# A change to a kernel

A Trainium2 kernel in Tile for eight cores. Each change is traced through the code before it is run; then its result is given, and at the end why.

## The inputs

From the reference program:

~~~python
kernel_name = 'mk_conv_preact_d2_conv_nchw512_r2_0f2770'
~~~

The reference program's inputs, by name, type and shape, before any split over the cores:

~~~text
x: bfloat16 [2, 256, 32, 32]
L0_conv_norm_w: bfloat16 [256]
L0_conv_norm_b: bfloat16 [256]
L0_conv_in_proj_w: bfloat16 [1024, 256]
L0_conv_conv_w: bfloat16 [512, 1, 4]
L0_conv_conv_b: bfloat16 [512]
L0_conv_x_proj_w: bfloat16 [48, 512]
L0_conv_dt_proj_w: bfloat16 [512, 16]
L0_conv_dt_proj_b: bfloat16 [512]
L0_conv_A_log: bfloat16 [512, 16]
L0_conv_D: bfloat16 [512]
L0_conv_out_proj_w: bfloat16 [256, 512]
L1_conv_qkv_w: bfloat16 [768, 256]
L1_conv_dw_w: bfloat16 [768, 1, 5, 5]
L1_conv_pw_w: bfloat16 [96, 8, 8]
L1_conv_proj_w: bfloat16 [256, 512]
L1_conv_bn_gamma: bfloat16 [256]
L1_conv_bn_beta: bfloat16 [256]
L1_conv_bn_mean: bfloat16 [256]
L1_conv_bn_var: bfloat16 [256]
~~~

## The kernel

This version passes the check below.

~~~python
import numpy as np
import ml_dtypes
import concourse.bass as bass
from concourse import mybir
from concourse.libnrt import PhysicalAddress, logical_to_physical_core_id
from concourse.replica_groups import get_dma_mask_from_physical
F32 = mybir.dt.float32
BF16 = mybir.dt.bfloat16
ACT = mybir.ActivationFunctionType
ALU = mybir.AluOpType
GROUP = ("core_b", "hbm")
TOKENS = 1024
FRONT = 512
SCAN = [(0, 512), (512, 384), (896, 128)]
BLOCKS = 16
SKEW = 6
DECAY = 2
POOL_PAIRS = [{1, 3}, {0, 2, 4}, {0, 1, 2, 3, 4}]
ENGINES = {mybir.EngineType.PE, mybir.EngineType.DVE, mybir.EngineType.Activation, mybir.EngineType.Pool}
def input_shard_spec():
    return {
        "x": ("core_a", None, None, None),
        "L0_conv_conv_w": (GROUP, None, None),
        "L0_conv_conv_b": (GROUP,),
        "L0_conv_x_proj_w": (None, GROUP),
        "L0_conv_dt_proj_w": (GROUP, None),
        "L0_conv_dt_proj_b": (GROUP,),
        "L0_conv_A_log": (GROUP, None),
        "L0_conv_D": (GROUP,),
        "L1_conv_qkv_w": (GROUP, None),
        "L1_conv_dw_w": (GROUP, None, None, None),
        "L1_conv_pw_w": (GROUP, None, None),
    }
def _tables():
    p = np.arange(128)
    ident = np.eye(128)
    gather = (np.arange(248)[None, :] == p[:, None] // 16 + 120).astype(np.float64)
    bd8 = (p[:, None] // 8 == p[None, :] // 8).astype(np.float64)
    hm = (p[:, None] // 8 == np.arange(16)[None, :]).astype(np.float64)
    center = np.concatenate([ident - 1 / 256, np.full((128, 128), -1 / 256)], axis=1)
    fold = (p[:, None] % 64 == np.arange(64)[None, :]).astype(np.float64)
    early = np.concatenate([ident, center, gather, bd8, hm, fold], axis=1).astype(ml_dtypes.bfloat16)
    k = np.arange(96)
    head, part, chan = k // 24, (k % 24) // 8, k % 8
    q = np.arange(128)
    late = []
    for m in range(2):
        for c in range(2):
            want = np.where(q < 64, *[(1, 2), (2, 0)][m])
            match = (4 * c + head[:, None] == (q[None, :] % 64) // 8) & (part[:, None] == want[None, :])
            late += [match, match & (chan[:, None] == q[None, :] % 8)]
    place = (head[:, None] == np.arange(32)[None, :] // 8) & (chan[:, None] == np.arange(32)[None, :] % 8)
    late = np.concatenate(late + [place], axis=1).astype(ml_dtypes.bfloat16)
    gm = (bd8 / 8192).astype(np.float32)
    rep = np.zeros((8, 128, 128))
    for core in range(8):
        mine = (p // 64 == core // 4)[:, None]
        rep[core] = mine * (p[:, None] % 16 == p[None, :] % 16)
    return early, late, gm, rep.astype(ml_dtypes.bfloat16)
def kernel(tc, ins, outs):
    nc = tc.nc
    early_np, late_np, gm_np, rep_np = _tables()
    tabs = {k: nc.inline_tensor(v, name=k + "_tab") for k, v in [("early", early_np), ("late", late_np), ("gm", gm_np), ("rep", rep_np)]}
    with (
        tc.sbuf_pool(name="per", bufs=1) as per,
        tc.sbuf_pool(name="work", bufs=2) as work,
        tc.psum_pool(name="ps", bufs=2) as psum,
    ):
        dtr = [per.tile([128, FRONT], F32, name=f"dtr{k}") for k in range(2)]
        bcr = [per.tile([128, 2 * FRONT], BF16, name=f"bcr{k}") for k in range(2)]
        last = len(SCAN) - 1
        yr = [per.tile([128, 8, n if k == last else n // 8], BF16, name=f"yr{k}") for k, (_, n) in enumerate(SCAN)]
        xs = [per.tile([128, 8, 2, n // 8], BF16, name=f"xs{k}") for k, (_, n) in enumerate(SCAN[:last])]
        x2g = [per.tile([128, 8, 2, 2, n // 8], BF16, name=f"x2g{k}") for k, (_, n) in enumerate(SCAN[:last])]
        stg = [per.tile([128, 8, 8], F32, name=f"stg{k}") for k in range(last)]
        x2r = per.tile([128, 8, 2, 128], BF16, name="x2r")
        attr = per.tile([128, 8, 128], BF16, name="attr")
        finr = per.tile([128, 2, 2, TOKENS], BF16, name="finr")
        landing = dict(dtr=dtr, bcr=bcr, yr=yr, xs=xs, x2g=x2g, stg=stg, x2r=x2r, attr=attr, finr=finr)
        received = [t[:] for t in dtr + bcr + yr + xs + x2g + stg + [x2r, attr, finr]]
        with tc.collective(replica_groups=[list(range(8))], shared_outs=received, sems=3 * len(SCAN) + 6) as cc:
            sems = list(cc.sems)
            def exchange(*pairs, **pattern):
                sem = sems.pop()
                inc = sum(cc.remote_dma_broadcast_einops(dst, src, remote_sem=sem, **pattern) for dst, src in pairs)
                cc.wait_inc(sem, inc, acquire=[dst for dst, _ in pairs])
            def collect(pieces):
                slots = [sems.pop() for _ in pieces]
                for arm in tc.SwitchCoreId([mybir.EngineType.Pool]):
                    first = arm.logical - arm.logical % 8
                    phys = [logical_to_physical_core_id(first + r, arm.node_id_4) for r in range(8)]
                    masks = [get_dma_mask_from_physical(p, phys[0]) for p in phys]
                    root = PhysicalAddress.from_phys(phys[0], node_id=arm.node_id_4)
                    me = arm.logical % 8
                    for (src, land), sem in zip(pieces, slots):
                        cc.remote_dma(land[:, 128 * me : 128 * me + 128], src, remote_sem=sem, pid=root.pnc, routing_id=root.rid, dma_engine_mask=masks[me])
                    if me == 0:
                        for (_, land), sem in zip(pieces, slots):
                            cc.wait_inc(sem, sum(m.bit_count() for m in masks), acquire=[land])
            with tc.manual_schedule(engines=ENGINES):
                _body(tc, nc, ins, outs[0], tabs, per, work, psum, exchange, collect, **landing)
def _body(tc, nc, ins, out, tabs, per, work, psum, exchange, collect, dtr, bcr, yr, xs, x2g, stg, x2r, attr, finr):
    V, S, G, T = nc.vector, nc.scalar, nc.gpsimd, nc.tensor
    def bank(tag, dtype=F32):
        width = 512 if dtype == F32 else 1024
        return psum.tile([128, width], dtype, name="b" + tag, tag=tag, bufs=1 if tag in "yz" else 2)
    xall = per.tile([128, 2, TOKENS], BF16, name="xall")
    xt = [xall[:, c, :] for c in range(2)]
    xsrc = ins["x"][0].rearrange("c h w -> c (h w)")
    nc.sync.dma_start(out=xt[0], in_=xsrc[0:128, :])
    S.dma_start(out=xt[1], in_=xsrc[128:256, :])
    early = per.tile([128, tabs["early"].shape[1]], BF16, name="early")
    nc.sync.dma_start(out=early[:], in_=tabs["early"][:, :])
    cuts = np.cumsum([0, 128, 256, 248, 128, 16, 64])
    ident, center, gath, bd8, hm, fold = [early[:, a:b] for a, b in zip(cuts[:-1], cuts[1:])]
    rows_a = per.tile([7, 128], BF16, name="rows_a")
    for k, name in enumerate(["norm_w", "norm_b"]):
        G.dma_start(out=rows_a[2 * k : 2 * k + 2, :], in_=ins["L0_conv_" + name][:].rearrange("(c p) -> c p", p=128))
    for k, name in enumerate(["conv_b", "dt_proj_b", "D"]):
        G.dma_start(out=rows_a[4 + k : 5 + k, :], in_=ins["L0_conv_" + name][:].unsqueeze(0))
    cw = per.tile([128, 4], BF16, name="cw")
    G.dma_start(out=cw[:], in_=ins["L0_conv_conv_w"][:, 0, :])
    gm = per.tile([128, 128], F32, name="gm")
    nc.sync.dma_start(out=gm[:], in_=tabs["gm"][:, :])
    pid = nc.sync.partition_id()
    wi = per.tile([128, 2, 256], BF16, name="wi")
    wi_src = ins["L0_conv_in_proj_w"][:, :].rearrange("(s q p) c -> q p s c", s=2, q=4)
    nc.sync.dma_start(out=wi[:], in_=wi_src[bass.ds(pid % 4, 1)].rearrange("a p s c -> (a p) s c"))
    wx = per.tile([48, 128], BF16, name="wx")
    nc.sync.dma_start(out=wx[:], in_=ins["L0_conv_x_proj_w"][:, :])
    rep = per.tile([128, 128], BF16, name="rep")
    nc.sync.dma_start(out=rep[:], in_=tabs["rep"][bass.ds(pid, 1), :, :].rearrange("a p c -> (a p) c"))
    wdt = per.tile([128, 16], BF16, name="wdt")
    nc.sync.dma_start(out=wdt[:], in_=ins["L0_conv_dt_proj_w"][:, :])
    alog = per.tile([16, 128], BF16, name="alog")
    nc.sync.dma_start(out=alog[:], in_=ins["L0_conv_A_log"][:, :].rearrange("(k d) n -> k (d n)", k=16))
    wo = per.tile([128, 2, 512], BF16, name="wo")
    nc.sync.dma_start(out=wo[:], in_=ins["L0_conv_out_proj_w"][:, :].rearrange("(c p) d -> p c d", p=128))
    late = per.tile([96, tabs["late"].shape[1]], BF16, name="late")
    nc.sync.dma_start(out=late[:], in_=tabs["late"][:, :])
    dwn = per.tile([96, 2, 25], BF16, name="dwn")
    pwn = per.tile([96, 2, 8], BF16, name="pwn")
    nc.sync.dma_start(out=dwn[:], in_=ins["L1_conv_dw_w"][:, 0, :, :].rearrange("(c p) a b -> p c (a b)", c=2))
    nc.sync.dma_start(out=pwn[:], in_=ins["L1_conv_pw_w"][:, :, :].rearrange("(c g) o i -> (g o) c i", c=2))
    wq = per.tile([96, 2, 256], BF16, name="wq")
    nc.sync.dma_start(out=wq[:], in_=ins["L1_conv_qkv_w"][:, :].rearrange("(c p) d -> p c d", p=96))
    rows_b = per.tile([8, 128], BF16, name="rows_b")
    for k, name in enumerate(["gamma", "beta", "mean", "var"]):
        nc.sync.dma_start(out=rows_b[2 * k : 2 * k + 2, :], in_=ins["L1_conv_bn_" + name][:].rearrange("(c p) -> c p", p=128))
    wp = per.tile([128, 2, 4, 2, 64], BF16, name="wp")
    for c in range(2):
        for g in range(2):
            nc.sync.dma_start(
                out=wp[:, c, :, 1 - g, :],
                in_=ins["L1_conv_proj_w"][128 * c : 128 * c + 128, 256 * g : 256 * g + 256].rearrange("p (j i) -> p j i", j=4))
    eps = per.tile([128, 1], F32, name="eps")
    V.memset(eps[:], 1e-5)
    tiny = per.tile([128, 1], F32, name="tiny")
    V.memset(tiny[:], 1e-15)
    half = per.tile([128, 8], F32, name="half")
    V.memset(half[:], -0.5)
    preload = per.tile([128, 1], F32, name="preload")
    euler = per.tile([128, 16], F32, name="euler")
    V.memset(euler[:], float(np.e))
    ones = per.tile([128, 1], BF16, name="ones")
    V.memset(ones[:], 1.0 / 256.0)
    blank = per.tile([128, 512], BF16, name="blank")
    V.memset(blank[:], 0.0)
    xin = per.tile([128, TOKENS + 4], BF16, name="xin")
    V.memset(xin[:, 0:4], 0.0)
    V.memset(finr[:, :, 0, :].bitcast(F32), 0.0)
    warm = per.tile([128, 2], F32, name="warm")
    S.activation(warm[:, 0:1], eps[:], ACT.Abs_reciprocal_sqrt, bias=eps[:])
    grp, grp_v, grp_s, grp_g = [e.snap(e.partition_id() // 4) for e in [T, V, S, G]]
    def heat(n, tag="z", width=512):
        t = bank(tag)
        for _ in range(n):
            T.matmul(t[:, 0:width], blank[:, 0:128], blank[:, 0:width], start=True, stop=True)
    def put(t, views):
        col = 0
        for v in views:
            rows, width = v.shape[0], v.free_size()
            T.transpose(t[0:width, col : col + rows], v, ident[0:rows, 0:rows])
            col += rows
    def inverse_std(dst, var, table):
        m = var.shape[0]
        if table:
            S.activation(dst, var, ACT.Abs_reciprocal_sqrt, bias=eps[0:m, :])
        else:
            V.tensor_scalar(var, var, 0.0, 1e-5, ALU.max, ALU.add)
            G.tensor_tensor(dst, var, half[0:m, 0 : var.free_size()], ALU.pow)
    def group_sum(g, stats, first, final):
        T.matmul(g[:, 0:4], gm[:], stats, start=first, stop=final)
    def group_scale(g, name):
        var = per.tile([128, 2], F32, name=name + "v")
        mean = per.tile([128, 2], F32, name=name + "m")
        V.tensor_copy(mean[:], g[:, 0:2])
        V.tensor_tensor(var[:], g[:, 0:2], mean[:], ALU.mult)
        V.tensor_tensor(var[:], g[:, 2:4], var[:], ALU.subtract)
        scale = per.tile([128, 2], F32, name=name + "s")
        inverse_std(scale[:], var[:], True)
        shift = per.tile([128, 2], F32, name=name + "t")
        return mean, scale, shift
    def group_shift(mean, scale, shift):
        V.scalar_tensor_tensor(shift[:], mean[:], -1.0, scale[:], ALU.mult, ALU.mult)
    def token_stats(src, sq, n):
        nb = n // 128
        st = bank("g")
        for w, pair in enumerate([src, sq]):
            for b in range(nb):
                for c in range(2):
                    T.matmul(st[:, nb * w + b : nb * w + b + 1], pair[c][:, 128 * b : 128 * b + 128], ones[:], start=(c == 0), stop=(c == 1))
        return st
    def token_scale(st, n, table, dst):
        m, nb = min(n, 128), max(n // 128, 1)
        var = work.tile([128, 4], F32, name="lnv")
        v = var[0:m, 0:nb]
        V.tensor_copy(v, st[0:m, 0:nb])
        yield
        V.tensor_tensor(v, v, v, ALU.mult)
        yield
        V.tensor_tensor(v, st[0:m, nb : 2 * nb], v, ALU.subtract)
        inverse_std(dst, v, table)
    def run(*steps):
        live = list(steps)
        while live:
            live = [g for g in live if next(g, live) is not live]
    def spread(cols, n):
        bc = bank("g")
        for b in range(n // 128):
            T.matmul(bc[:, 128 * b : 128 * b + 128], cols[:, b : b + 1].to_broadcast([128, 128]), ident, start=True, stop=True)
        return bc
    def centered(src, mats, n, tags):
        res = [bank(tag) for tag in tags]
        for o in range(2):
            for c in range(2):
                T.matmul(res[o][:, 0:n], mats(o, c), src[c], start=(c == 0), stop=(c == 1))
        return res
    img = [per.tile([128, 36, 36], BF16, name=f"img{m}") for m in range(2)]
    vT = per.tile([128, 8, 130], BF16, name="vT")
    taps = [per.tile([128, 25, 32], BF16, name=f"taps{m}") for m in range(2)]
    bnf = per.tile([128, 4, 2], F32, name="bnf")
    small = {}
    for m in range(2):
        G.memset(img[m][:], 0.0)
    G.memset(vT[:, :, 128:130], 1.0)
    G.memset(finr[:, :, 1, :].bitcast(F32), 0.0)
    heat(7)
    xg = [per.tile([128, TOKENS], BF16, name=f"xg{c}") for c in range(2)]
    xc = per.tile([128, TOKENS], BF16, name="xc")
    sz = per.tile([128, TOKENS], BF16, name="sz")
    st1 = per.tile([128, 5], F32, name="st1")
    for c in range(2):
        V.tensor_scalar(xg[c][:], xt[c], 1.0, 0.0, ALU.mult, ALU.add, accum_out=st1[:, c : c + 1])
        part = slice(0, TOKENS if c == 0 else TOKENS // 2)
        S.activation((xc if c == 0 else sz)[:, part], xt[c][:, part], ACT.Square, accum_out=st1[:, 2 + c : 3 + c])
    half_x = xt[1][:, TOKENS // 2 :]
    V.scalar_tensor_tensor(xin[:, 4 + TOKENS // 2 :], half_x, 1.0, half_x, ALU.mult, ALU.mult, accum_out=st1[:, 4:5])
    g = bank("g")
    group_sum(g, st1[:, 0:4], True, False)
    T.matmul(g[:, 3:4], gm[:], st1[:, 4:5], start=False, stop=True)
    m1, s1, _ = group_scale(g, "g1")
    heat(3)
    t = bank("y", BF16)
    put(t, [rows_a[:]])
    vec = per.tile([128, 7], F32, name="vec")
    vecb = per.tile([128, 7], BF16, name="vecb")
    S.copy(vecb[:], t[:, 0:7])
    S.copy(vec[:], t[:, 0:7])
    tw = bank("dt")
    for c in range(2):
        T.matmul(tw[:, 128 * c : 128 * c + 128], vecb[:, c : c + 1].to_broadcast([128, 128]), ident, start=True, stop=True)
    wrow = per.tile([128, 2, 128], BF16, name="wrow")
    S.copy(wrow[:].rearrange("p a b -> p (a b)"), tw[:, 0:256])
    cmat = per.tile([128, 2, 2, 128], BF16, name="cmat")
    for o in range(2):
        for c in range(2):
            G.tensor_tensor(cmat[:, o, c, :], wrow[:, o, :], center[:, 0:128] if o == c else center[:, 128:256], ALU.mult)
    bounds = per.tile([128, 2, 2], F32, name="bounds")
    G.tensor_scalar(bounds[:, 0, :], vec[:, 2:4], -1.0, -10.0, ALU.mult, ALU.add)
    G.tensor_scalar(bounds[:, 1, :], vec[:, 2:4], -1.0, 10.0, ALU.mult, ALU.add)
    wiT = per.tile([128, 4, 128], BF16, name="wiT")
    t = bank("y", BF16)
    put(t, [wi[:, s, 128 * c : 128 * c + 128] for s in range(2) for c in range(2)])
    S.copy(wiT[:].rearrange("p a b -> p (a b)"), t[:, 0:512])
    cdiag = per.tile([128, 5, 128], BF16, name="cdiag")
    cwf = per.tile([128, 4], F32, name="cwf")
    G.tensor_copy(cwf[:], cw[:])
    for k in range(4):
        G.tensor_scalar(cdiag[:, k, :], ident, cwf[:, k : k + 1], None, ALU.mult)
    bin_ = per.tile([128, 2], F32, name="bin")
    wxT = per.tile([128, 48], BF16, name="wxT")
    dtp = [per.tile([16, FRONT], F32, name=f"dtp{k}") for k in range(2)]
    bcp = [per.tile([16, 2, FRONT], BF16, name=f"bcp{k}") for k in range(2)]
    fr = [slice(FRONT * k, FRONT * k + FRONT) for k in range(2)]
    sq, pu, pz, st, bc, xl = {}, {}, {}, {}, {}, {}
    def apply_group(k):
        for c in range(2):
            V.tensor_scalar(xg[c][:, fr[k]], xt[c][:, fr[k]], m1[:, c : c + 1], s1[:, c : c + 1], ALU.subtract, ALU.mult)
        for c in range(2):
            V.tensor_scalar(xg[c][:, fr[k]], xg[c][:, fr[k]], 10.0, -10.0, ALU.min, ALU.max)
    def square(k):
        sq[k] = [work.tile([128, FRONT], BF16, name="sq", bufs=4) for _ in range(2)]
        for c in range(2):
            S.activation(sq[k][c][:], xg[c][:, fr[k]], ACT.Square)
    def stats(k):
        st[k] = token_stats([xg[c][:, fr[k]] for c in range(2)], [q[:] for q in sq[k]], FRONT)
    def normalize(k):
        xl[k] = []
        for o in range(2):
            v = work.tile([128, FRONT], BF16, name=f"xl{o}")
            xl[k].append(v)
            V.tensor_tensor(v[:], pu[k][o][:], rrow[k][:], ALU.mult)
            yield
            V.tensor_scalar(v[:], v[:], bounds[:, 0, o : o + 1], bounds[:, 1, o : o + 1], ALU.max, ALU.min)
            yield
    rrow = {}
    def row(k):
        bc = spread(invb[k], FRONT)
        rrow[k] = work.tile([128, FRONT], BF16, name="rrow")
        S.copy(rrow[k][:], bc[:])
    def in_proj(k, s):
        for c in range(2):
            T.matmul(pz[k][s][:], wiT[:, 2 * s + c, :], xl[k][c][:], start=(c == 0), stop=(c == 1))
    def causal_conv(k, tag):
        pc = bank(tag)
        for j in range(4):
            T.matmul(pc[:], cdiag[:, j, :], xin[:, 1 + fr[k].start + j : 1 + fr[k].stop + j], start=(j == 0), stop=(j == 3))
        return pc
    def x_proj(k):
        pd = [bank(tag) for tag in "yzg"]
        for w in range(3):
            T.matmul(pd[w][0:16, :], wxT[:, 16 * w : 16 * w + 16], xc[:, fr[k]], start=True, stop=True)
        return pd
    def send_front(k):
        exchange((dtr[k][:], dtp[k][:]), (bcr[k][:], bcp[k][:].rearrange("p a f -> p (a f)")), repeat="R p f -> S (R p) f")
    invb = [per.tile([128, 4], BF16, name=f"invb{k}") for k in range(2)]
    apply_group(0)
    square(0)
    apply_group(1)
    heat(3)
    stats(0)
    pu[0] = centered([xg[c][:, fr[0]] for c in range(2)], lambda o, c: cmat[:, o, c, :], FRONT, ["dx", "dx"])
    run(token_scale(st[0], FRONT, True, invb[0][:]))
    sq[1] = [work.tile([128, FRONT], BF16, name="sq", bufs=4) for _ in range(2)]
    for c in range(2):
        V.tensor_tensor(sq[1][c][:], xg[c][:, fr[1]], xg[c][:, fr[1]], ALU.mult)
    row(0)
    t = bank("y")
    for s in range(2):
        for c in range(2):
            T.matmul(t[:, s : s + 1], wiT[:, 2 * s + c, :], vecb[:, 2 + c : 3 + c], start=(c == 0), stop=(c == 1))
    V.tensor_copy(bin_[:], t[:, 0:2])
    t = bank("y", BF16)
    put(t, [wx[:]])
    V.tensor_copy(wxT[:], t[:, 0:48])
    stats(1)
    pu[1] = centered([xg[c][:, fr[1]] for c in range(2)], lambda o, c: cmat[:, o, c, :], FRONT, ["dt", "dt"])
    S.activation(warm[:, 1:2], rrow[0][:, 0:1], ACT.Silu)
    run(normalize(0), token_scale(st[1], FRONT, False, invb[1][:]))
    sel = per.tile([128, 128, 16], BF16, name="sel")
    G.tensor_copy(sel[:], ident.unsqueeze(2).to_broadcast([128, 128, 16]))
    wdr = per.tile([128, 8, 16], BF16, name="wdr")
    G.tensor_copy(wdr[:], wdt[:].unsqueeze(1).to_broadcast([128, 8, 16]))
    G.tensor_scalar(cdiag[:, 4, :], ident, vec[:, 6:7], None, ALU.mult)
    masked = [per.tile([96, 2, 16, 8], BF16, name=f"pwm{m}") for m in range(2)]
    tap_lhs = [[late[:, 256 * (2 * m + c) : 256 * (2 * m + c) + 256] for c in range(2)] for m in range(2)]
    for m in range(2):
        for c in range(2):
            G.tensor_tensor(masked[m][:, c], pwn[:, c].unsqueeze(1).to_broadcast([96, 16, 8]), tap_lhs[m][c][:, 0:128].rearrange("p (a b) -> p a b", b=8), ALU.mult)
    heat(2)
    pz[0] = [bank("dx") for _ in range(2)]
    in_proj(0, 0)
    V.tensor_scalar(xin[:, 4 : 4 + FRONT], pz[0][0][:], bin_[:, 0:1], None, ALU.add)
    in_proj(0, 1)
    row(1)
    pc = causal_conv(0, "y")
    S.activation(xc[:, fr[0]], pc[:], ACT.Silu, bias=vec[:, 4:5])
    run(normalize(1))
    pz[1] = [bank("dt") for _ in range(2)]
    pd = x_proj(0)
    S.copy(dtp[0][:], pd[0][0:16, :])
    V.tensor_copy(bcp[0][:, 0, :], pd[1][0:16, :])
    S.copy(bcp[0][:, 1, :], pd[2][0:16, :])
    send_front(0)
    in_proj(1, 0)
    V.tensor_scalar(xin[:, 4 + FRONT : 4 + 2 * FRONT], pz[1][0][:], bin_[:, 0:1], None, ALU.add)
    in_proj(1, 1)
    for k in range(2):
        S.activation(sz[:, fr[k]], pz[k][1][:], ACT.Silu, bias=bin_[:, 1:2])
    own = per.tile([128, 1], F32, name="own")
    V.tensor_reduce(own[:], rep[:, 0:16], mybir.AxisListType.X, ALU.add)
    t = bank("g", BF16)
    put(t, [wdr[:].rearrange("p a b -> p (a b)"), alog[:]])
    wdT = per.tile([128, 128], F32, name="wdT")
    V.tensor_scalar(wdT[:], t[:, 0:128], own[:], None, ALU.mult)
    nega = per.tile([128, 16], F32, name="nega")
    V.tensor_scalar(nega[:], t[:, 128:144], 82.5, None, ALU.min)
    G.tensor_tensor(nega[:], euler[:], nega[:], ALU.pow)
    G.tensor_scalar(nega[:], nega[:], -1.0, None, ALU.mult)
    pc = causal_conv(1, "z")
    S.activation(xc[:, fr[1]], pc[:], ACT.Silu, bias=vec[:, 4:5])
    S.activation(warm[:, 1:2], xc[:, TOKENS - 1 :], ACT.Softplus)
    for m in range(2):
        pt = bank("g")
        for c in range(2):
            T.matmul(pt[:, 0:32], masked[m][:, c].rearrange("p a b -> p (a b)"), late[:, 1024:1056], start=(c == 0), stop=(c == 1))
        for c in range(2):
            T.matmul(pt[:, 32:57], tap_lhs[m][c][:, 128:256], dwn[:, c, :], start=(c == 0), stop=(c == 1))
        small[m] = per.tile([128, 57], BF16, name=f"taps{m}s")
        V.tensor_copy(small[m][:], pt[:, 0:57])
    def make_taps(m):
        G.tensor_tensor(taps[m][:], small[m][:, 0:32].unsqueeze(1).to_broadcast([128, 25, 32]), small[m][:, 32:57].unsqueeze(2).to_broadcast([128, 25, 32]), ALU.mult)
    woT = per.tile([128, 4, 256], BF16, name="woT")
    wqT = per.tile([128, 2, 192], BF16, name="wqT")
    wqq = per.tile([128, 2, 128], BF16, name="wqq")
    wpT = per.tile([128, 4, 256], BF16, name="wpT")
    bns = per.tile([128, 2, 2], F32, name="bns")
    def late_weights():
        for dst, src in [(woT, lambda c, j: wo[:, c, 128 * j : 128 * j + 128]), (wpT, lambda c, j: wp[:, c, j].rearrange("p g i -> p (g i)"))]:
            for c in range(2):
                t = bank("g", BF16)
                put(t, [src(c, j) for j in range(4)])
                yield
                S.copy(dst[:, :, 128 * c : 128 * c + 128], t[:, 0:512].rearrange("p (j o) -> p j o", j=4))
        for c in range(2):
            t = bank("g", BF16)
            put(t, [wq[:, r, 128 * c : 128 * c + 128] for r in range(2)])
            yield
            src = t[:, 0:192].rearrange("p (h s i) -> p s h i", h=8, s=3)
            for s in range(2):
                S.copy(wqT[:, c, 64 * s : 64 * s + 64].rearrange("p (h i) -> p h i", h=8), src[:, s + 1])
                S.copy(wqq[:, c, 64 * s : 64 * s + 64].rearrange("p (h i) -> p h i", h=8), src[:, 2 - 2 * s])
        t = bank("g", BF16)
        put(t, [rows_b[:]])
        yield
        S.copy(bnf[:].rearrange("p a b -> p (a b)"), t[:, 0:8])
    dt = per.tile([128, TOKENS], BF16, name="dt")
    dtx = per.tile([128, TOKENS], BF16, name="dtx")
    brep = per.tile([128, TOKENS], BF16, name="brep")
    crep = per.tile([128, TOKENS], BF16, name="crep")
    def spread_bc(k):
        pr = [bank("g") for _ in range(2)]
        for w in range(2):
            T.matmul(pr[w][:], rep[:], bcr[k][:, w * FRONT : w * FRONT + FRONT], start=True, stop=True)
        return pr
    def steps_dt(k):
        pdt = bank("dt")
        T.matmul(pdt[:], wdT[:], dtr[k][:], start=True, stop=True)
        S.activation(dt[:, fr[k]], pdt[:], ACT.Softplus, bias=vec[:, 5:6])
    selw = sel[:].rearrange("p a b -> p (a b)")
    yg = per.tile([128, TOKENS], BF16, name="yg")
    x2 = per.tile([128, 2, TOKENS], BF16, name="x2")
    st2 = per.tile([128, len(SCAN), 4], F32, name="st2")
    oc = per.tile([128, 2, 128], BF16, name="oc")
    x2s = [per.tile([128, 2, 2, n // 8], BF16, name=f"x2s{k}") for k, (_, n) in enumerate(SCAN[:-1])]
    sts = [per.tile([128, 2, 4], F32, name=f"sts{k}") for k in range(len(SCAN) - 1)]
    last = len(SCAN) - 1
    def hold(n):
        for _ in range(1 if done_exp else 1 + n):
            yield
    def layer_tail(k):
        lo, n = SCAN[k]
        f = n // 8
        m = n if k == last else 2 * f
        po = bank("g")
        for c in range(2):
            for j in range(4):
                if k == last:
                    y = yr[k][:, bass.ds(grp * 4 + j, 1), :].rearrange("p a f -> p (a f)")
                else:
                    y = yr[k][:].rearrange("p (b j) f -> p b j f", b=2)[:, :, j, :]
                T.matmul(po[:, c * m : c * m + m], woT[:, j, 128 * c : 128 * c + 128], y, start=(j == 0), stop=(j == 3))
        yield from hold(1)
        V.tensor_scalar(oc[:, :, 0:m], po[:, 0 : 2 * m].rearrange("p (c f) -> p c f", c=2), 10.0, -10.0, ALU.min, ALU.max)
        yield from hold(3)
        q = work.tile([128, 2, 128], BF16, name="sq3")
        S.activation(q[:, :, 0:m], oc[:, :, 0:m], ACT.Square)
        yield
        st = bank("g")
        for w, src in enumerate([oc, q]):
            for c in range(2):
                T.matmul(st[0:m, w : w + 1], src[:, c, 0:m], ones[:], start=(c == 0), stop=(c == 1))
        mid = bank("g")
        for o in range(2):
            for c in range(2):
                T.matmul(mid[:, o * m : o * m + m], center[:, 0:128] if o == c else center[:, 128:256], oc[:, c, 0:m], start=(c == 0), stop=(c == 1))
        yield from hold(1)
        inv = work.tile([128, 1], BF16, name="lni")
        yield from token_scale(st, m, bool(done_exp), inv[0:m, :])
        yield from hold(3)
        bc = bank("g")
        T.matmul(bc[:, 0:m], inv[0:m, :].to_broadcast([m, 128]), ident[0:m, 0:m], start=True, stop=True)
        yield from hold(1)
        r = work.tile([128, 128], BF16, name="rrow2")
        S.copy(r[:, 0:m], bc[:, 0:m])
        if not done_exp:
            yield
        o2 = work.tile([128, 2, 128], BF16, name="o2")
        V.tensor_tensor(o2[:, :, 0:m], mid[:, 0 : 2 * m].rearrange("p (c f) -> p c f", c=2), r[:, 0:m].unsqueeze(1).to_broadcast([128, 2, m]), ALU.mult)
        if not done_exp:
            yield
        V.tensor_scalar(o2[:, :, 0:m], o2[:, :, 0:m], -10.0, None, ALU.max)
        pieces = []
        for c in range(2):
            if k == last:
                pieces.append((o2[:, c, 0:m], xt[c][:, lo : lo + n], x2[:, c, lo : lo + n], st2[:, k, c : c + 1], st2[:, k, 2 + c : 3 + c]))
            for b in range(2 if k < last else 0):
                pieces.append((o2[:, c, b * f : b * f + f], xs[k][:, 4 * b, c, :], x2s[k][:, b, c, :], sts[k][:, b, c : c + 1], sts[k][:, b, 2 + c : 3 + c]))
        for src, res, dst, acc, _ in pieces:
            V.scalar_tensor_tensor(dst, src, 10.0, res, ALU.min, ALU.add, accum_out=acc)
        yield "sums"
        yield from hold(2)
        for c, (_, _, dst, _, squares) in enumerate(pieces):
            q = work.tile([128, 128], BF16, name="sq2")
            if done_exp and (c or k < last):
                V.scalar_tensor_tensor(q[:, 0 : dst.free_size()], dst, 1.0, dst, ALU.mult, ALU.mult, accum_out=squares)
            else:
                S.activation(q[:, 0 : dst.free_size()], dst, ACT.Square, accum_out=squares)
        if k < last:
            flat = lambda t: t.rearrange("p b c f -> p (b c f)")
            exchange(
                (x2g[k][:].rearrange("p r b c f -> p r (b c f)"), flat(x2s[k][:])),
                (stg[k][:], sts[k][:].rearrange("p b x -> p (b x)")), repeat="R p f -> S p R f")
    def early_x2(k, g):
        return x2g[k][:, :, bass.ds(g, 1), :, :].rearrange("p r a c f -> p r (a c) f")
    blocks = [(k, i) for k in range(len(SCAN)) for i in range(BLOCKS)]
    pairs = {(k, j): per.tile([128, 2, SCAN[k][1]], BF16, name=f"h{k}_{j}") for k in range(2) for j in range(BLOCKS // 2)}
    for j in range(BLOCKS // 2):
        pairs[2, j] = pairs[0, j]
    hs = {(k, i): pairs[k, i // 2][:, i % 2, 0 : SCAN[k][1]] for k, i in blocks}
    py, left, aa, bs, us, ws = {}, {}, {}, {}, {}, {}
    spill = tc.dram_tile([128, TOKENS], BF16, name="spill")
    def spill_dtx(k):
        nc.sync.dma_start(out=spill[:, fr[k]], in_=dtx[:, fr[k]])
    def feed_b(k, i, direct=False):
        lo, n = SCAN[k]
        spread = k == 0 and i < 6
        pair = k, i - i % 2
        if i % 2 == 0:
            bs[pair] = work.tile([128, 2, 512], BF16, name="bb", bufs=SKEW // 2 + 2)
            if not direct:
                us[pair] = work.tile([128, 2, 512], BF16, name="u", bufs=3)
        b = bs[pair]
        if spread:
            p2 = bank("dx")
            T.matmul(p2[:, 0:n], selw[:, 128 * i : 128 * i + 128], dtx[:, lo : lo + n], start=True, stop=True)
            if direct:
                V.tensor_tensor(b[:, i % 2, 0:n], p2[:, 0:n], brep[:, lo : lo + n], ALU.mult)
                return
            S.copy(us[pair][:, i % 2, 0:n], p2[:, 0:n])
        else:
            nc.sync.dma_start(
                out=us[pair][:, i % 2, 0:n],
                in_=spill[8 * i : 8 * i + 8, lo : lo + n].unsqueeze(1).to_broadcast([8, 16, n]))
        if spread and i < 4:
            G.tensor_tensor(b[:, i % 2, 0:n], us[pair][:, i % 2, 0:n], brep[:, lo : lo + n], ALU.mult)
        elif i % 2:
            G.tensor_tensor(b[:, :, 0:n], us.pop(pair)[:, :, 0:n], brep[:, lo : lo + n].unsqueeze(1).to_broadcast([128, 2, n]), ALU.mult)
    def feed_a(k, i):
        lo, n = SCAN[k]
        p1 = bank("dt")
        T.matmul(p1[:, 0:n], selw[:, 128 * i : 128 * i + 128], dt[:, lo : lo + n], start=True, stop=True)
        a = work.tile([128, 512], F32, name="a", bufs=SKEW - DECAY + 2)
        S.activation(a[:, 0:n], p1[:, 0:n], ACT.Exp, scale=nega[:, i : i + 1])
        aa[k, i] = a
    def scan(k, i):
        n = SCAN[k][1]
        a, b = aa[k, i], bs[k, i - i % 2][:, i % 2, :]
        init = 0.0 if k == 0 else hs[k - 1, i][:, SCAN[k - 1][1] - 1 :]
        V.tensor_tensor_scan(hs[k, i], a[:, 0:n], b[:, 0:n], init, ALU.mult, ALU.add)
    def weigh(k, i):
        lo, n = SCAN[k]
        pool = i // 2 in POOL_PAIRS[k]
        w = work.tile([128, 2, 512], BF16, name="wg" if pool else "w", bufs=2 if pool else 3)
        (G if pool else V).tensor_tensor(w[:, :, 0:n], pairs[k, i // 2][:, :, 0:n], crep[:, lo : lo + n].unsqueeze(1).to_broadcast([128, 2, n]), ALU.mult)
        for q in range(2):
            ws[k, i - 1 + q] = w[:, q, 0:n]
    def gather(k, i):
        lo, n = SCAN[k]
        if k not in py:
            py[k] = bank("yz"[k % 2])
            left[k] = BLOCKS
            T.matmul(py[k][:, 0:n], cdiag[:, 4, :], xc[:, lo : lo + n], start=True, stop=False)
        left[k] -= 1
        T.matmul(py[k][:, 0:n], gath[:, 120 - 8 * i : 248 - 8 * i], ws.pop((k, i)), start=False, stop=(left[k] == 0))
    def gate(k):
        lo, n = SCAN[k]
        y = yg[:, lo : lo + n]
        V.tensor_tensor(y, py[k][:, 0:n], sz[:, lo : lo + n], ALU.mult)
        if k == last:
            exchange((yr[k][:], y), repeat="R p f -> S p R f")
        else:
            exchange((yr[k][:], y.rearrange("p (s f) -> p s f", s=8)), rearrange="R p S f -> S p R f")
    weights = late_weights()
    tails, due, done_exp = {}, {}, []
    make_taps(0)
    make_taps(1)
    steps_dt(0)
    pr = spread_bc(0)
    V.tensor_copy(brep[:, fr[0]], pr[0][:])
    S.activation(preload[:], brep[:, 0:1], ACT.Exp, scale=0.0)
    pd = x_proj(1)
    V.tensor_copy(dtp[1][:], pd[0][0:16, :])
    V.tensor_tensor(dtx[:, fr[0]], dt[:, fr[0]], xc[:, fr[0]], ALU.mult)
    spill_dtx(0)
    for i in range(2):
        feed_b(0, i, True)
    V.tensor_copy(crep[:, fr[0]], pr[1][:])
    total = len(blocks) + SKEW + 1
    for step in range(total):
        at = lambda d: blocks[step - d] if 0 <= step - d < len(blocks) else None
        closing = at(SKEW + 1) and at(SKEW + 1)[1] == BLOCKS - 1
        if closing:
            for d in range(SKEW + 9, SKEW, -1):
                if at(d) in ws:
                    gather(*at(d))
        if step == 0:
            for i in range(DECAY):
                feed_a(0, i)
        if at(0):
            if step >= 2:
                feed_b(*at(0))
        if at(DECAY) and step >= 2 * DECAY:
            feed_a(*at(DECAY))
            if at(DECAY) == blocks[-1]:
                S.activation(warm[:, 0:1], aa[blocks[-1]][:, 0:1], ACT.Abs_reciprocal_sqrt, bias=eps[:])
                done_exp.append(True)
        if at(SKEW):
            scan(*at(SKEW))
        if at(SKEW + 1) and at(SKEW + 1)[1] % 2 and at(SKEW + 1)[1] < BLOCKS - 1:
            weigh(*at(SKEW + 1))
        if at(SKEW) and at(SKEW)[1] == BLOCKS - 1:
            weigh(*at(SKEW))
        if at(SKEW) and at(SKEW)[1] == BLOCKS - 1:
            for d in range(SKEW + 8, SKEW + 1, -1):
                if at(d) in ws:
                    gather(*at(d))
                    if at(d)[0] < last:
                        heat(1, "dx")
        elif not closing:
            for d in [SKEW + 7, SKEW + 4]:
                if at(d) in ws and (at(d)[1] // 2 in POOL_PAIRS[at(d)[0]]) == (d == SKEW + 7):
                    gather(*at(d))
        if closing and at(SKEW + 1)[0] == last:
            gate(last)
        if at(SKEW + 2) and at(SKEW + 2)[0] < last and at(SKEW + 2)[1] == BLOCKS - 1:
            k = at(SKEW + 2)[0]
            gate(k)
            tails[k], due[k] = layer_tail(k), step + [5, 5][k]
        if step == 5:
            S.copy(bcp[1][:, 0, :], pd[1][0:16, :])
        if step == 6:
            S.copy(bcp[1][:, 1, :], pd[2][0:16, :])
            send_front(1)
        if step == 5:
            exchange(*[(xs[k][:], xall[:, :, lo : lo + n].rearrange("p c (s f) -> p c s f", s=8)) for k, (lo, n) in enumerate(SCAN[:-1])], rearrange="R p c S f -> S p R c f")
        if step == 10:
            pr = spread_bc(1)
            S.copy(brep[:, fr[1]], pr[0][:])
            S.copy(crep[:, fr[1]], pr[1][:])
        if step == 13:
            steps_dt(1)
        if step == 15:
            V.tensor_tensor(dtx[:, fr[1]], dt[:, fr[1]], xc[:, fr[1]], ALU.mult)
            spill_dtx(1)
        if step > 16:
            next(weights, None)
        if at(SKEW) and at(SKEW)[0] > 0:
            heat(1, "dx", [0, 512, 384][at(SKEW)[0]])
        for k in tails:
            if due[k] <= step < total - 2:
                next(tails[k], None)
                if k == 0:
                    next(tails[k], None)
    for _ in weights:
        pass
    for k in range(last - 1):
        run(tails[k])
    first, final = tails[last - 1], layer_tail(last)
    while next(first) != "sums":
        pass
    heat(3, "y")
    next(final)
    heat(3, "y")
    next(final)
    run(first)
    for _ in range(2):
        next(final)
    heat(2, "y")
    for _ in range(3):
        next(final)
    for k in range(last):
        V.tensor_reduce(st2[:, k, :], stg[k][:, :, bass.ds(grp_v * 4, 4)].rearrange("p r x -> p x r"), mybir.AxisListType.X, ALU.add)
    while next(final) != "sums":
        pass
    g2 = bank("dx")
    for k in range(last):
        group_sum(g2, st2[:, k, :], k == 0, False)
    heat(5, "y")
    run(final)
    group_sum(g2, st2[:, last, :], False, True)
    G.tensor_scalar(bns[:, 0, :], bnf[:, 3, :], 1e-5, None, ALU.add)
    G.tensor_tensor(bns[:, 0, :], bns[:, 0, :], half[:, 0:2], ALU.pow)
    G.tensor_tensor(bns[:, 0, :], bns[:, 0, :], bnf[:, 0, :], ALU.mult)
    G.tensor_tensor(bns[:, 1, :], bnf[:, 2, :], bns[:, 0, :], ALU.mult)
    G.tensor_tensor(bns[:, 1, :], bnf[:, 1, :], bns[:, 1, :], ALU.subtract)
    for k in range(last):
        lo, n = SCAN[k]
        for c in range(2):
            G.tensor_copy(x2[:, c, lo : lo + n].rearrange("p (r f) -> p r f", r=8), early_x2(k, grp_g)[:, :, c, :])
    exchange((x2r[:], x2[:].rearrange("p c (s f) -> p c s f", s=8)), rearrange="R p c S f -> S p R c f")
    m2, s2, t2 = group_scale(g2, "g2")
    heat(6, "dt")
    xn = xg
    qall = dtx
    kT = per.tile([128, 8, 128], BF16, name="kT")
    def scale_group(k):
        lo, n = SCAN[k]
        for c in range(2):
            dst = xn[c][:, lo : lo + n]
            src = x2[:, c, lo : lo + n]
            if k < last:
                dst, src = dst.rearrange("p (r f) -> p r f", r=8), early_x2(k, grp_v)[:, :, c, :]
            V.tensor_scalar(dst, src, m2[:, c : c + 1], s2[:, c : c + 1], ALU.subtract, ALU.mult)
    def project(m, k, tag):
        pq = bank(tag)
        for c in range(2):
            T.matmul(pq[:], (wqT, wqq)[m][:, c, 0:128], xn[c][:, 512 * k : 512 * k + 512], start=(c == 0), stop=(c == 1))
        dst = img[m][:, 2 + 16 * k : 18 + 16 * k, 2:34]
        src = pq[:].rearrange("p (a b) -> p a b", a=16)
        if k > m:
            V.tensor_copy(dst, src)
        else:
            S.copy(dst, src)
        return pq
    def conv(image, banks, split=1):
        stride = 2 * split
        for step in range(-(-25 // stride)):
            for r, m in image.items():
                for c in range(4):
                    tap = stride * step + 2 * (r // 2) * (split - 1) + c // 2
                    if tap >= 25:
                        continue
                    dy, dx = divmod(tap, 5)
                    y0 = 16 * (c % 2) + dy
                    T.matmul(
                        banks[r][32 * c : 32 * c + 32, :].rearrange("p (a b) -> p a b", a=16),
                        taps[m][32 * r : 32 * r + 32, tap, :],
                        img[m][32 * r : 32 * r + 32, y0 : y0 + 16, dx : dx + 32],
                        start=(step == 0), stop=(tap + stride >= 25), tile_position=(32 * r, 32 * c),
                    )
    def evacuate(banks, name, spare=()):
        parts = []
        for r, b in enumerate(banks):
            part = spare[r] if r < len(spare) else per.tile([128, 512], BF16, name=f"part{name}{r}")
            if r % 2:
                S.copy(part[:], b[:])
            else:
                V.tensor_copy(part[:], b[:])
            parts.append(part)
        return parts
    def turn(parts, tag):
        pk = bank(tag)
        for r in range(2):
            for b in range(4):
                col = 128 * b + 64 * r
                for w in range(r, len(parts), 2):
                    T.matmul(pk[:, col : col + 64], parts[w][:, 128 * b : 128 * b + 128], fold, start=(w == r), stop=(w + 2 >= len(parts)))
        return pk[:].rearrange("p (b r z i) -> p z b r i", b=4, r=2, z=2)
    def lanes(t, z):
        return t[:, 4 * z : 4 * z + 4, 0:64].rearrange("p b (r i) -> p b r i", r=2)
    def agg_query(k):
        pa = bank("dt")
        for r in range(2):
            T.matmul(pa[32 * r : 32 * r + 32, :], fold[:, 32 * k : 32 * k + 32], pq[r][:], start=True, stop=True, tile_position=(0, 32 * r))
        S.activation(qall[0:64, 512 * k : 512 * k + 512], pa[0:64, :], ACT.Relu)
    scale_group(0)
    project(0, 0, "dx")
    own_q = [project(1, 0, "y")]
    for k in range(1, len(SCAN)):
        scale_group(k)
    project(0, 1, "dx")
    own_q.append(project(1, 1, "z"))
    for k in range(2):
        pk = bank("g")
        for b in range(4):
            for c in range(2):
                T.matmul(pk[:, 128 * b : 128 * b + 128], xn[c][:, 128 * (4 * k + b) : 128 * (4 * k + b) + 128], wqT[:, c, 0:128], start=(c == 0), stop=(c == 1))
        pv = pk[:].rearrange("p (b c) -> p b c", b=4)
        V.tensor_scalar(kT[:, 4 * k : 4 * k + 4, 64:128], pv[:, :, 0:64], 0.0, None, ALU.max)
        S.copy(vT[:, 4 * k : 4 * k + 4, 64:128], pv[:, :, 64:128])
    for k in range(2):
        S.activation(qall[64:128, 512 * k : 512 * k + 512], own_q[k][64:128, :], ACT.Relu)
    bx = [bank(tag) for tag in ["dx", "dx", "dt", "dt"]]
    conv({0: 0, 1: 0, 2: 1, 3: 1}, bx)
    pk_ = evacuate(bx[0:2], "k")
    pq = evacuate(bx[2:4], "q")
    bv = [bank(tag) for tag in ["g", "g", "y", "z"]]
    conv({0: 1, 1: 1, 2: 0, 3: 0}, bv, split=2)
    pv_ = evacuate(bv, "v", [t[:, fr[k]] for t in (sz, yg) for k in range(2)])
    pv = turn(pk_, "dx")
    for z in range(2):
        V.tensor_scalar(lanes(kT, z), pv[:, z], 0.0, None, ALU.max)
    for k in range(2):
        agg_query(k)
    pv = turn(pv_, "y")
    pks = bank("z")
    for b in range(8):
        T.matmul(pks[:, 0:2], kT[:, b, :], vT[:, b, 128:130], start=(b == 0), stop=(b == 7))
    ks = per.tile([128, 1], F32, name="ks")
    V.tensor_copy(ks[:], pks[:, 0:1])
    ksm = per.tile([128, 128], BF16, name="ksm")
    V.tensor_scalar(ksm[:], bd8, ks[:], None, ALU.mult)
    S.copy(lanes(vT, 0), pv[:, 0])
    V.tensor_copy(lanes(vT, 1), pv[:, 1])
    att = xc
    pden, pn, root = [bank("dx") for _ in range(2)], [], []
    T.matmul(pden[0][:], ksm[:], qall[:, 0:512], start=True, stop=True)
    pvk = bank("z")
    for b in range(8):
        T.matmul(pvk[:, 0:128], kT[:, b, :], vT[:, b, 0:128], start=(b == 0), stop=(b == 7))
    T.matmul(pden[1][:], ksm[:], qall[:, 512:1024], start=True, stop=True)
    vk = per.tile([128, 128], BF16, name="vk")
    V.tensor_tensor(vk[:], pvk[:, 0:128], bd8, ALU.mult)
    for k in range(2):
        pn.append(bank("dt"))
        T.matmul(pn[k][:], vk[:], qall[:, 512 * k : 512 * k + 512], start=True, stop=True)
    for k in range(2):
        root.append(work.tile([128, 512], F32, name="root"))
        S.activation(root[k][:], pden[k][:], ACT.Abs_reciprocal_sqrt, bias=tiny[:])
    V.tensor_tensor(root[0][:], root[0][:], root[0][:], ALU.mult)
    S.activation(root[1][:], root[1][:], ACT.Square)
    for k in range(2):
        V.tensor_tensor(att[:, 512 * k : 512 * k + 512], pn[k][:], root[k][:], ALU.mult)
    xb = per.tile([128, 2, 2, 128], BF16, name="xb")
    exchange((attr[:], att[:].rearrange("p (s f) -> p s f", s=8)), rearrange="R p S f -> S p R f")
    for b in range(2):
        for c in range(2):
            V.tensor_scalar(xb[:, b, c, :], x2r[:, 4 * b, c, :], bns[:, 1, c : c + 1], None, ALU.add)
    heat(8, "dx")
    fin = per.tile([128, 2, 2, 128], BF16, name="fin")
    for b in range(2):
        for c in range(2):
            pf = bank("g" if b == 0 else "yz"[c])
            for j in range(4):
                T.matmul(pf[:, 0:128], wpT[:, j, 128 * c : 128 * c + 128], attr[:, 4 * b + j, :], start=(j == 0), stop=(j == 3))
            V.scalar_tensor_tensor(fin[:, b, c, :], pf[:, 0:128], bns[:, 0, c : c + 1], xb[:, b, c, :], ALU.mult, ALU.add)
    collect([(fin[:, b, c, :], finr[:, b, c, :]) for b in range(2) for c in range(2)])
    for b in range(2):
        for c in range(2):
            nc.sync.dma_start(out=out[b, 128 * c : 128 * c + 128].rearrange("c h w -> c (h w)"), in_=finr[:, b, c, :])
~~~

## The check

Each version is built for the chip and then run in the instruction-level simulator with its race detector on. The run must end, and the outputs must be finite and agree with the reference within bounds. A version can fail by a data race, a semaphore race, a deadlock, NaN or inf, wrong values, a read of memory that it has not written, or a refusal by the build. The simulator fills memory that was never written with NaN and refuses most reads of bytes that still belong to an earlier tile. Tile gives a tile its slot at its first write; tiles of one tag take their slots in the order in which the code first writes them, while other ready work may be reordered; a deadlock over slots is found when the kernel is built.

## Change 1, to the kernel above

~~~diff
--- before.py
+++ after.py
@@ -168,7 +168,6 @@
     V.memset(blank[:], 0.0)
     xin = per.tile([128, TOKENS + 4], BF16, name="xin")
     V.memset(xin[:, 0:4], 0.0)
-    V.memset(finr[:, :, 0, :].bitcast(F32), 0.0)
     warm = per.tile([128, 2], F32, name="warm")
     S.activation(warm[:, 0:1], eps[:], ACT.Abs_reciprocal_sqrt, bias=eps[:])
     grp, grp_v, grp_s, grp_g = [e.snap(e.partition_id() // 4) for e in [T, V, S, G]]
@@ -244,7 +243,6 @@
     for m in range(2):
         G.memset(img[m][:], 0.0)
     G.memset(vT[:, :, 128:130], 1.0)
-    G.memset(finr[:, :, 1, :].bitcast(F32), 0.0)
     heat(7)
     xg = [per.tile([128, TOKENS], BF16, name=f"xg{c}") for c in range(2)]
     xc = per.tile([128, TOKENS], BF16, name="xc")
@@ -710,6 +708,7 @@
         for c in range(2):
             G.tensor_copy(x2[:, c, lo : lo + n].rearrange("p (r f) -> p r f", r=8), early_x2(k, grp_g)[:, :, c, :])
     exchange((x2r[:], x2[:].rearrange("p c (s f) -> p c s f", s=8)), rearrange="R p c S f -> S p R c f")
+    G.memset(finr[:].bitcast(F32), 0.0)
     m2, s2, t2 = group_scale(g2, "g2")
     heat(6, "dt")
     xn = xg
~~~

### Trace

1. Hunk one drops `V.memset(finr[:, :, 0, :].bitcast(F32), 0.0)` from the start-up run on VectorE. Hunk two drops the Pool memset of `finr[:, :, 1, :]`. Hunk three adds `G.memset(finr[:].bitcast(F32), 0.0)` on Pool after the `x2r` exchange and before `group_scale(g2, "g2")`. Only `finr` is touched: one `per` tile of [128, 2, 2, 1024] BF16, 8192 bytes per partition. No tag, PSUM bank, semaphore or size changes.

2. Operand legality. `finr[:]` read as F32 is [128, 2, 2, 512], contiguous and of even BF16 length. It lies in SBUF, and Pool may write SBUF. The old halves [:, :, 0, :] and [:, :, 1, :] together give exactly this range, so nothing stays unwritten. Closed.

3. Who needs the zeros? Every core runs `nc.sync.dma_start(out=out[b, ...], in_=finr[:, b, c, :])` four times. The `collect` lines address `phys[0]` only, so cores 1 to 7 receive nothing in `finr` and without a memset would read memory that was never written. The new memset precedes these reads in the code, and the read after write on `finr` is one that Tile tracks, so the SP DMAs wait for it. Closed.

4. Does anything read or write `finr` between the old and new places? The name occurs in the landing list, the removed lines, `collect` and the output DMAs. No intermediate reader exists. Closed.

5. Does a removed VectorE or Pool write carry a wait that others used? On VectorE the neighbours are the `xin` memset and later `tensor_scalar` work on `xg`; on Pool they are the `vT` memset and the `cmat` products. Each has its own tracked operands. `vT[:, :, 128:130]` is still written early and read by the `pks` matmuls. Closed.

6. Late neighbours on Pool: before the memset stand the `bns` arithmetic, the four `G.tensor_copy` lines into `x2`, and the `x2r` exchange. After it no Pool compute remains; the rest is communication. The memset covers 2048 words per partition, a few microseconds at most. `group_scale` uses VectorE, and ScalarE through `inverse_std(..., True)`, so it does not wait on Pool.

7. The main suspicion: can a peer's block land in core 0's `finr` before core 0's memset and then be zeroed, or race with it? Core r sends `fin[:, b, c, :]` into columns 128r to 128r+127. Its own memset says nothing about core 0's. An ordering must come through messages.

8. Following it: `fin` is computed from `pf`, whose matmuls read `attr[:, 4 * b + j, :]` for b = 0, 1 and j = 0 to 3, hence all eight blocks. `exchange((attr[:], ...))` ends in `cc.wait_inc(sem, inc, acquire=[dst])`, so core r has core 0's block before its `pf`. Core 0 sends that block after the memset in the code. For core 7 as for core 1, the landing follows core 0's `attr` send.

9. Is core 0's `attr` send after its memset? `manual_schedule(engines=ENGINES)` includes Pool, so Pool keeps code order. `collect` places remote sends in a Pool switch; the engine of `exchange` is in a helper that is not printed. If it is Pool, the send is queued behind the memset. The Trainium skill's GPSIMD page calls completion a semaphore matter: consecutive Pool instructions are no barrier between the Q7 cores. The send shares no bytes with the memset, so no explicit wait between the two is seen.

10. How wide is that opening? The `attr` send also waits for `att`, which follows `group_scale`, `project`, two 25-tap convolutions, `turn`, `pden` and `pn`. The remote cores then do a further exchange wait, matmuls and VectorE work before sending. The memset thus ends long before any landing in time; wrong values need an implausible delay. What remains is whether the detector credits Pool's queue order, which the printed lines leave open.

11. Root's own block: core 0's send to itself writes `finr` locally as a tracked write after the memset, and `wait_inc(..., acquire=[land])` with the full sum of masks precedes the output DMAs. Zeros survive on core 0 nowhere, since eight blocks of 128 fill 1024 columns. Closed.

12. Weighing: no certain fault was found. The riskiest access is core 0's late memset against peers' landings, ordered by Pool's code order into the `attr` exchange and its `wait_inc`. The possible failure is a data race reported because the send carries no wait on the memset's completion. A pass is forecast, with moderate doubt.

Verdict before the run: it passes the check (chance of passing: 56 in 100).

### Result

The version failed with a data race.

~~~text
concourse.bass_interp.WorkerRaceCondition: Worker process crashed during simulation: 1 (exit code 1)
Worker 1 raised bass_rust.RaceCondition: Multi-core race on finr_118: prior op issued by core 0, current op issued by core 0 (detected on core 0)
WRITE(finr_118) without proper synchronization with prior op WRITE(finr_118) which is core 0 Pool instruction #82, but this WRITE is only synchronized with core 0 Pool instructions through #81.
Prior Instruction I-1328 :  PL Memset out=[dt.float32@finr_118_set:[[2048, 128], [1, 2048]]] mode=Const constant=0  update:S[Pool_88]++1 layer=timed_kernel
Current Instruction I-1847 :  PL RemoteDMAHostgenTriggerAnt wait:S[monotonic_255]>=R[Pool_monotonic_255_cnt] out=[dt.bfloat16@finr_118_set:[[4096, 128], [1, 128]]] in=[dt.bfloat16@fin_1805_set:[[512, 128], [1, 128]]] local_sem_update=SyncUpdate(sync_type='semaphore', id=116, ant_name='DMAHOSTGEN0_88', update_mode='sem-add-imm', update_value=16, update_reg=None) dma_engine_masks=[65535] alu_ops=[0] n_srcs=[1] n_dsts=[1] dst_core_ids=[4] dst_routing_ids=[0] dst_write_sems=[105] dst_write_sem_names=['collective_4_88'] src_core_ids=[256] src_read_sems=[256] src_read_sem_names=['']  layer=timed_ker [cut]
Prior Instruction Traceback:
File "kernel.py", line 101, in kernel
_body(tc, nc, ins, outs[0], tabs, per, work, psum, exchange, collect, **landing)
File "kernel.py", line 711, in _body
G.memset(finr[:].bitcast(F32), 0.0)
Current Instruction Traceback:
File "kernel.py", line 101, in kernel
_body(tc, nc, ins, outs[0], tabs, per, work, psum, exchange, collect, **landing)
File "kernel.py", line 848, in _body
collect([(fin[:, b, c, :], finr[:, b, c, :]) for b in range(2) for c in range(2)])
E
~~~

## Trying a fix

The message pairs the prior write I-1328, Pool #82, the memset at line 711, with the current write I-1847, a send from `collect` at line 848 issued by core 0 into the first 128 columns. That send is synchronized only through Pool #81, likely the last `G.tensor_copy` into `x2`. Hunk three put the memset behind those copies and the `x2r` exchange, where no later Pool compute result leads any sender past it; Pool queue order supplies no completion. Step 11 wrongly closed this for core 0's own block, and peers share the gap. A repair needs a completed memset before every send. Placed before the copies, it is covered by the wait on them: core 0's `x2r` send, each receiver's acquire of `x2r`, `xb`, `fin`, `collect`. The start-up stays free.

~~~diff
--- before.py
+++ after.py
@@ -704,4 +704,5 @@
     G.tensor_tensor(bns[:, 1, :], bnf[:, 2, :], bns[:, 0, :], ALU.mult)
     G.tensor_tensor(bns[:, 1, :], bnf[:, 1, :], bns[:, 1, :], ALU.subtract)
+    G.memset(finr[:].bitcast(F32), 0.0)
     for k in range(last):
         lo, n = SCAN[k]
@@ -709,5 +710,4 @@
             G.tensor_copy(x2[:, c, lo : lo + n].rearrange("p (r f) -> p r f", r=8), early_x2(k, grp_g)[:, :, c, :])
     exchange((x2r[:], x2[:].rearrange("p c (s f) -> p c s f", s=8)), rearrange="R p c S f -> S p R c f")
-    G.memset(finr[:].bitcast(F32), 0.0)
     m2, s2, t2 = group_scale(g2, "g2")
     heat(6, "dt")
~~~

The `x2r` exchange reads what the later Pool copies write, so a count that covers them covers the memset too. Every core's `fin` reads `xb`, which reads the acquired `x2r`; thus core 0's own and all peers' landings follow the zeros. Bytes, tags and semaphore counts stay the same. The remaining risk is that the output reads on cores 1 to 7 show a missing order that the first report hid, which seems unlikely. Chance of passing: 90 in 100.

The patched version passed the check.

The run confirms that the memset, ahead of the `x2` copies, satisfies the detector for every landing; that the peers' landings also raced was never reported; the patched version was not run on a chip. It cures the fault and keeps one late memset, but gives up its place behind the `x2r` exchange, whose Pool copies now queue after it. That #81 is the last copy rests on a count not printed.

## Why change 1 failed

A remote write needs an order that covers the completion of the earlier local write; the message itself shows that a later place on Pool was not accepted as one. Before the change, later Pool and VectorE results, which the senders' data waited for, carried the two early memsets past their counts.

On a chip the memset would very likely have finished before any landing, since two convolutions and the attention lie between, but nothing orders its completion before them (not run).

The trace in hindsight. Step 11 went wrong: "core 0's send to itself writes `finr` locally as a tracked write after the memset". The call passes `land` only as a remote destination, and the local acquisition is the later `cc.wait_inc(..., acquire=[land])`, which orders later accesses, not the landing.

Step 9 reached the right doubt, no wait on the memset, but step 10 argued from elapsed time, which is no ordering. Step 6 already held the deciding fact, "After it no Pool compute remains". Step 5 checked only the neighbours' operands and missed that the early memsets had been covered by later results on their own engines. Step 12 named a data race as possible, yet for the peers' landings rather than core 0's own.

The patched version supplies what step 6 showed to be missing: Pool compute behind the memset, whose result a send waits for.

To carry over. When a memset of a remote-write landing buffer moves, follow its completion into the data that each sender, the core itself included, waits for; a later send on the same Pool queue was not accepted as that order here.
